# A change to a kernel

A Trainium2 kernel in raw Bass. Each change is traced through the code before it is run; then its result is given, and at the end why.

## The inputs

From the reference program:

~~~python
kernel_name = 'mk_vit_tower_d1_tok_img256_r4_248e32'
~~~

The reference program's inputs, by name, type and shape:

~~~text
x: float32 [32, 64, 64, 64]
L0_tok_ln_q_w: float32 [64]
L0_tok_ln_q_b: float32 [64]
L0_tok_Wq: float32 [64, 64]
L0_tok_ln_kv_w: float32 [64]
L0_tok_ln_kv_b: float32 [64]
L0_tok_Wkv: float32 [128, 64]
L0_tok_proj_w: float32 [64, 64]
L0_tok_proj_b: float32 [64]
L0_attn_Wx: float32 [64, 128]
L0_attn_bx: float32 [128]
L0_attn_Wbc: float32 [64, 256]
L0_attn_bbc: float32 [256]
L0_attn_Wd: float32 [64, 128]
L0_attn_bd: float32 [128]
L0_attn_Wy: float32 [128, 64]
L0_attn_by: float32 [64]
L0_ffn_w1s: float32 [255, 64]
L0_ffn_b1s: float32 [255]
L0_ffn_w2s: float32 [255, 64, 64]
L0_ffn_b2s: float32 [255, 64]
~~~

## The kernel

This version passes the check below. Parts that the changes do not touch are left out, as marked.

~~~python
import numpy as np
import concourse.bass as bass
from concourse import mybir
from contextlib import ExitStack
F32 = mybir.dt.float32
F32R = mybir.dt.float32r
ALU = mybir.AluOpType
ACT = mybir.ActivationFunctionType
AX = mybir.AxisListType
P = 128
B, C, HW = 32, 64, 64
S = 4
# ... lines 13 to 18 left out
TILES = B // 2
CH = 512
# ... lines 21 to 27 left out
def front(nc, ctx, banks, x):
    f = {}
    for slot, parts in ((1, (("w_p", (4, N_ST), F32), ("w_d", (2, N_ST), F32), ("w_y", (C,), F32), ("b_p", (5,), F32), ("top_d", (1,), F32), ("top", (1,), F32),
                             ("eps", (1,), F32), ("part_above", (2,), F32), ("xn2", (2, TOK), F32), ("mag", (2 * TOK,), F32), ("decay", (2, 2 * TOK), F32),
                             ("om", (2, 2 * TOK), F32))),
                        (2, (("w1", (256,), F32), ("b1", (256,), F32), ("b1_rest", (256,), F32), ("b1_part", (2, 256), BF16),
                             ("b1_sum", (256,), BF16), ("sq2", (TOK,), F32), ("r2", (TOK,), F32), ("drive", (2 * TOK,), F32), ("states", (2 * TOK,), F32),
                             ("y", (2 * TOK,), F32))),
                        (0, (("lg", (2, 8, 256), F32),))):
        at = 0
        for name, shape, dt in parts:
# ... lines 39 to 49 left out
    f["proj"] = banks.enter_context(nc.psum_tensor("s_proj", [P, 2, CH], F32))
# ... lines 51 to 57 left out
def half(b):
    return slice(C * b, C * b + C)
def tokenizer(nc, ctx, A, h1, avg, cen, x, f):
    def sb(name, shape, dt=F32):
        return ctx.enter_context(nc.sbuf_tensor(name, shape, dt))
    def bank(name):
        return ctx.enter_context(nc.psum_tensor(name, [P, CH], F32))
    def sem(name):
        return ctx.enter_context(nc.semaphore(name))
# ... lines 67 to 109 left out
    EPS_SET, AVERAGE, PARTS, FOLDED = 1, 2, 5, 6
# ... lines 111 to 123 left out
    block = ctx.enter_context(nc.Block(no_gpsimd_drain=True))
# ... lines 125 to 133 left out
    def _(pool):
        g = nc.gpsimd
        n = [0]
        def step(ins):
            ins.then_inc(masks, 1)
            n[0] += 1
            pool.wait_ge(masks, n[0])
        def band(view, fill_outside, lo_base, lo_pat, lo_mul, hi_base, hi_pat, hi_mul):
            step(g.affine_select(out=view, in_=view, compare_op=ALU.is_ge, fill=fill_outside, base=lo_base,
                                 pattern=lo_pat, channel_multiplier=lo_mul))
            step(g.affine_select(out=view, in_=view, compare_op=ALU.is_ge, fill=fill_outside, base=hi_base,
                                 pattern=hi_pat, channel_multiplier=hi_mul))
# ... lines 146 to 150 left out
        step(g.affine_select(out=cen[:, :], in_=cen[:, :], compare_op=ALU.not_equal, fill=1.0, base=0,
                             pattern=[[-1, P]], channel_multiplier=1))
# ... lines 153 to 209 left out
    b_p2, b_d, b_l2 = f["proj"], f["bank_delta"], f["bank_ln2"]
# ... lines 211 to 467 left out
    def _(v):
        d = nc.vector
        def slot(n):
# ... lines 471 to 525 left out
        def shift_scores(t):
# ... lines 527 to 529 left out
            for h in range(2):
                d.tensor_tensor(hs(b_s, h), hs(b_s, h), hb(mx, h), ALU.subtract).then_inc(done["scores_shifted"], 1)
# ... lines 532 to 537 left out
        def scale_exps(t):
# ... lines 539 to 541 left out
            d.tensor_tensor(b_s[:, :], b_s[:, :], rkv[:, :], ALU.mult).then_inc(done["exps_scaled"], 1)
# ... lines 543 to 547 left out
        def weigh(t):
# ... lines 549 to 554 left out
            for h in range(2):
                d.tensor_tensor(hs(a_sb, h), hs(b_s, h), hb(rc, h), ALU.mult).then_inc(done["weights"], 1)
        def q_var(t):
# ... lines 558 to 560 left out
            d.scalar_tensor_tensor(rq[:, :], rq[:, :], -1.0, b_x[:, TOK:2 * TOK], ALU.mult, ALU.add).then_inc(done["q_var"], 1)
        def q_scale(t):
# ... lines 563 to 568 left out
            d.tensor_tensor(qs[:, :], b_x[:, 0:TOK], rq[:, :], ALU.mult).then_inc(done["q_scaled"], 1)
# ... lines 570 to 576 left out
        def zero_front():
# ... lines 578 to 582 left out
            d.memset(f["top"][:, :], DELTA_TOP).then_inc(zeroed, 1)
            d.memset(f["w1"][:, NODES:256], 0.0).then_inc(zeroed, 1)
        def delta_limit():
            v.wait_ge(f["is_loaded"], FRONT_LOADS)
            d.tensor_scalar(f["top_d"][:, :], f["b_p"][:, 3:4], -1.0, DELTA_TOP, ALU.mult, ALU.add).then_inc(f["is_negated"], 1)
        def bias_parts():
            b1, rest, part, above, total, parts = (f[n] for n in "b1 b1_rest b1_part part_above b1_sum is_parts".split())
# ... lines 590 to 592 left out
            d.scalar_tensor_tensor(rest[:, :], part[:, 0, :], above[:, 0:1], b1[:, :], ALU.mult, ALU.add).then_inc(parts, 1)
            v.wait_ge(parts, 2)
            d.tensor_copy(part[:, 1, :], rest[:, :]).then_inc(parts, 1)
            v.wait_ge(parts, 3)
            d.scalar_tensor_tensor(rest[:, :], part[:, 1, :], above[:, 1:2], rest[:, :], ALU.mult, ALU.add).then_inc(parts, 1)
            v.wait_ge(parts, 4)
            d.tensor_copy(total[:, :], rest[:, :]).then_inc(parts, 1)
        def normalise_first(i):
            v.wait_ge(f["is_rstd2"], i + 1)
            d.tensor_tensor(f["xn2"][:, i, :], b_l2[:, 0:TOK], f["r2"][:, :], ALU.mult).then_inc(f["is_norm2"], 1)
        def scan_first():
# ... lines 604 to 606 left out
            d.scalar_tensor_tensor(two(om[:, 0, :]), b_p2[:, :, 0:TOK], b_p[:, 1:2], two(om[:, 0, :]), ALU.add, ALU.mult).then_inc(f["is_gated"], 1)
            v.wait_ge(f["is_gated"], 1)
            d.scalar_tensor_tensor(two(drive[:, :]), b_p2[:, :, TOK:2 * TOK], b_p[:, 0:1], two(om[:, 0, :]), ALU.add, ALU.mult).then_inc(f["is_driven"], 1)
            v.wait_ge(f["is_driven"], 1)
            v.wait_ge(f["is_decayed"], 1)
            for b in range(2):
                s = slice(TOK * b, TOK * b + TOK)
                d.tensor_tensor_scan(states[:, s], decay[:, 0, s], drive[:, s], 0.0, ALU.mult, ALU.add).then_inc(f["is_scanned"], 1)
            v.wait_ge(f["is_scanned"], 2)
            v.wait_ge(f["is_proj_c"], 1)
            d.scalar_tensor_tensor(two(y[:, :]), b_p2[:, :, 0:TOK], b_p[:, 2:3], two(states[:, :]), ALU.add, ALU.mult).then_inc(f["is_gated_y"], 1)
        for t in range(TILES + 4):
            first = t == TILES + 2
# ... lines 620 to 657 left out
    def _(pe):
        mm = nc.tensor.matmul
# ... lines 660 to 771 left out
        def centre_first(i):
# ... lines 773 to 777 left out
            mm(b_l2[:, 0:TOK], cen[:, :], h1[:, TOK * i:TOK * i + TOK], start=True, stop=True).then_inc(f["is_centred2"], 1)
        def variance_first(i):
            pe.wait_ge(f["is_squared2"], i + 1)
            mm(b_l2[:, TOK:2 * TOK], avg[:, :], f["sq2"][:, :], start=True, stop=True).then_inc(f["is_var2"], 1)
# ... lines 782 to 854 left out
I32 = mybir.dt.int32
U32 = mybir.dt.uint32
NODES = 255
LEVELS = 8
NT = TILES * 4
ROW = 144
UNITS = 12
GRP = 32
BLK = 128
TOKENS = B * TOK
# ... lines 865 to 878 stand in the diff
        return ctx.enter_context(nc.semaphore("r_" + name))
    w_p, w_d, w_y, b_p, top_d, top, w1, b1_sum, eps = (f[n] for n in "w_p w_d w_y b_p top_d top w1 b1_sum eps".split())
    sq2, r2, xn2, mag, drive, states, y, decay, om, lg = (f[n] for n in "sq2 r2 xn2 mag drive states y decay om lg".split())
    sq3, r3 = (sb(n, [P, TOK]) for n in ("sq3", "r3"))
    xn3, h2 = (sb(n, [P, 2, TOK]) for n in ("xn3", "h2"))
    pay = sb("pay", [P, 2, QC, ROW])
    bits = sb("bits", [P, 2, LEVELS - 1, QC])
    pw = sb("pw", [P, 2, QC, 2])
    right, left = (sb(n, [P, QC]) for n in ("right", "left"))
    grp = sb("grp", [P, QC])
# ... lines 889 to 891 left out
    base = sb("base", [P, 2, GRP])
    rank, slot, slot_i = sb("rank", [P, QC, GRP]), sb("slot", [P, QC]), sb("slot_i", [P, 2, QC], I32)
    fill = sb("fill", [P, ROW])
    ones, block_no, row_at = sb("ones", [GRP, LATE]), sb("block_no", [GRP, LATE]), sb("row_at", [1, EARLY])
    upto, next_less = sb("upto", [GRP, GRP]), sb("next_less", [GRP, GRP])
    count, count_i = sb("count", [1, GRP]), sb("count_i", [GRP, 1], I32)
    full, used, rest, blocks, block_end, free_blocks, lead, lead_step = (sb(n, [GRP, 1]) for n in
        ("full", "used", "rest", "blocks", "block_end", "free_blocks", "lead", "lead_step"))
    ended = sb("ended", [GRP, LATE])
    at_block, lead_row = sb("at_block", [1, LATE]), sb("lead_row", [1, LATE])
    def bank(name, n=1):
        return banks.enter_context(nc.psum_tensor("s_" + name, [P, n, CH], F32))
    b_p2, b_d, b_l2, b_g = f["proj"], f["bank_delta"], f["bank_ln2"], bank("logits", 2)
    b_l3, b_t = (bank(n)[:, 0, :] for n in ("ln3", "turn"))
    consts, filled, table, wt_ready = (sem(n) for n in "consts filled table wt_ready".split())
    parts, centred2, squared2, var2, ln2, rstd2, norm2, proj_bx, proj_c, proj_d = (f["is_" + n] for n in
        "parts centred2 squared2 var2 ln2 rstd2 norm2 proj_bx proj_c proj_d".split())
    below_top, exp_delta, softplus, decayed, one_minus, gated, driven, scanned, gated_y = (f["is_" + n] for n in
        "below_top exp_delta softplus decayed one_minus gated driven scanned gated_y".split())
    centred3, squared3, var3, ln3, rstd3, norm3 = (sem(n + "3") for n in "centred squared var ln rstd norm".split())
    y_out, h2_ready = sem("y_out"), sem("h2_ready")
    h_rows, h_kept, x_rows, x_kept, logits, logits_kept = (sem(n) for n in "h_rows h_kept x_rows x_kept logits logits_kept".split())
    chosen, magnitudes, grouped, hot_ready, ranked, ranks_used, rank_hot, slotted, slots_ready, weights, steps, tables_ready = (sem(n) for n in
        "chosen magnitudes grouped hot_ready ranked ranks_used rank_hot slotted slots_ready weights steps tables_ready".split())
    table_part, table_sum = sem("table_part"), sem("table_sum")
    COUNTED, FLOORED, LEADS, ENDED = (1, 5), (2, 6), 7, (4, 10)
# ... lines 918 to 924 stand in the diff
    table_loads, late = [0], {}
    @block.sync
    def _(sp):
        n = 0
        def ld(dst, src):
            nonlocal n
            sp.dma_start(dst, src).then_inc(table, 16)
            n += 16
        sp.wait_ge(consts, CONST_ALL)
        spare = rows_d[SPARE * BLK:SPARE * BLK + BLK, :]
        sp.dma_start(spare, fill[:, :]).then_inc(filled, 16)
        sp.wait_ge(filled, 16)
        heads = rows_d[0:SPARE * BLK, :].rearrange("(g r) c -> g (r c)", g=GRP)
        pads = spare[0:BLK - 1, :].rearrange("(o r) c -> o (r c)", o=1)
        sp.dma_start(heads[:, 0:(BLK - 1) * ROW], pads.broadcast_to([GRP, (BLK - 1) * ROW])).then_inc(filled, 16)
        w2 = A["w2T"]
        for l in range(6):
            k, side = l // 2, l % 2
            n0, cn = 2 ** l - 1, 2 ** l
            if l == 5:
                ld(wt[half(side), :, k + 1, :], w2[:, n0:n0 + cn, :])
                continue
            r = GRP // cn
            for v in range(cn):
                ld(wt[half(side), v * r:(v + 1) * r, k + 1, :], w2[:, n0 + v:n0 + v + 1, :].broadcast_to([C, r, C]))
        for side in range(2):
            ld(wt[half(side), :, 4, :], w2[:, 63:127, :].rearrange("d (g u) o -> d g u o", u=2)[:, :, side, :])
# ... lines 952 to 969 stand in the diff
    def _(pool):
        g = nc.gpsimd
        n = [0]
        def step(ins):
            ins.then_inc(consts, 1)
            n[0] += 1
            pool.wait_ge(consts, n[0])
        step(g.memset(ident[:, :], 0.0))
        step(g.affine_select(out=ident[:, :], in_=ident[:, :], compare_op=ALU.not_equal, fill=1.0, base=0, pattern=[[-1, P]], channel_multiplier=1))
        step(g.memset(hot[:, QC, :], 0.0))
        step(g.iota(group_no[:, :], pattern=[[1, GRP]], base=0, channel_multiplier=0, allow_small_or_imprecise_dtypes=True))
        step(g.iota(region[:, :], pattern=[[REG * BLK, GRP]], base=BLK - 1, channel_multiplier=0, allow_small_or_imprecise_dtypes=True))
        step(g.iota(base[:, 0, :], pattern=[[REG * BLK, GRP]], base=BLK - 1, channel_multiplier=0, allow_small_or_imprecise_dtypes=True))
        step(g.memset(tri[:, :], 1.0))
        step(g.affine_select(out=tri[:, :], in_=tri[:, :], compare_op=ALU.is_ge, fill=0.0, base=-1, pattern=[[1, P]], channel_multiplier=-1))
# ... lines 985 to 992 stand in the diff
        step(g.memset(upto[:, :], 1.0))
        step(g.affine_select(out=upto[:, :], in_=upto[:, :], compare_op=ALU.is_ge, fill=0.0, base=0, pattern=[[1, GRP]], channel_multiplier=-1))
# ... lines 995 to 1000 stand in the diff
        def done(ins):
            ins.then_inc(weights, 1)
            m[0] += 1
            return ins
        def path_weights(c):
            if not live(c):
                return
            q = c % 2
            pool.wait_ge(magnitudes, 2 * c + 2)
            if c > 1:
                pool.wait_ge(scattered[c % 2], 16 * QC * (c // 2))
            u = lambda k: pay[:, q, :, P0 + 6 + k]
            done(g.iota(pay[:, q, :, ID0:ID0 + 1].bitcast(I32), pattern=[[P, QC], [0, 1]], base=P * QC * c, channel_multiplier=1))
            done(g.tensor_tensor(u(1), pw[:, q, :, 0], bits[:, q, 5, :], ALU.mult))
            done(g.tensor_tensor(right[:, :], pw[:, q, :, 1], bits[:, q, 5, :], ALU.mult))
            pool.wait_ge(weights, m[0])
            done(g.tensor_tensor(u(0), pw[:, q, :, 0], u(1), ALU.subtract))
            done(g.tensor_tensor(left[:, :], pw[:, q, :, 1], right[:, :], ALU.subtract))
            done(g.tensor_tensor(u(5), right[:, :], bits[:, q, 6, :], ALU.mult))
            pool.wait_ge(weights, m[0])
            done(g.tensor_tensor(u(4), right[:, :], u(5), ALU.subtract))
            done(g.tensor_tensor(u(3), left[:, :], bits[:, q, 6, :], ALU.mult))
# ... lines 1023 to 1025 left out
        def scatter(c, k):
            if not live(c):
                return
            if k == 0:
                pool.wait_ge(slots_ready, c + 1)
                pool.wait_ge(h_kept, 2 * c + 2)
                pool.wait_ge(x_kept, 2 * c + 2)
            if c < EARLY_CHUNKS - 1:
                if k == 1:
                    pool.wait_ge(decayed, 2 * (c + 2) + 2)
                if k == 2:
                    pool.wait_ge(x_kept, 2 * (c + 1) + 1)
# ... lines 1038 to 1045 left out
            g.indirect_dma_start(rows_d, bass.IndirectOffsetOnAxis(ap=slot_i[:, c % 2, k:k + 1], axis=0), pay[:, c % 2, k, :], None).then_inc(scattered[c % 2], 16)
# ... lines 1047 to 1054 left out
    def _(act):
        a = nc.scalar
        def square2(c, k):
# ... lines 1058 to 1063 left out
            a.activation(sq2[:, :], b_l2[:, 0:TOK], ACT.Square).then_inc(squared2, 1)
        def log_var2(c, k):
# ... lines 1066 to 1071 left out
            a.activation(r2[:, :], b_l2[:, TOK:2 * TOK], ACT.Ln, bias=eps[:, :]).then_inc(ln2, 1)
# ... lines 1073 to 1077 left out
        def delta_kept(c, k):
# ... lines 1079 to 1084 left out
            a.activation(mag[:, :], b_d[:, :], ACT.Relu, scale=-1.0, bias=top_d[:, :]).then_inc(below_top, 1)
        def delta_exp(c, k):
# ... lines 1087 to 1089 left out
            a.activation(mag[:, :], mag[:, :], ACT.Exp, scale=-1.0, bias=top[:, :]).then_inc(exp_delta, 1)
# ... lines 1091 to 1111 left out
        def residual(c, k):
# ... lines 1113 to 1119 left out
            a.activation(h2[:, i % 2, :], b_p2[:, 0, TOK:2 * TOK], ACT.Identity, bias=b_p[:, 4:5]).then_inc(h2_ready, 1)
        def square3(c, k):
# ... lines 1122 to 1127 left out
            a.activation(sq3[:, :], b_l3[:, 0:TOK], ACT.Square).then_inc(squared3, 1)
        def log_var3(c, k):
# ... lines 1130 to 1135 left out
            a.activation(r3[:, :], b_l3[:, TOK:2 * TOK], ACT.Ln, bias=eps[:, :]).then_inc(ln3, 1)
# ... lines 1137 to 1143 left out
        def keep_h(c, k):
# ... lines 1145 to 1147 left out
            if c > 1:
                act.wait_ge(scattered[c % 2], 16 * QC * (c // 2))
            a.activation(turned_rows(c, k, H0), b_t[:, 0:TOK].rearrange("p (f b c) -> p f b c", f=2, b=2), ACT.Copy).then_inc(h_kept, 1)
        def keep_x(c, k):
# ... lines 1152 to 1154 left out
            if c > 1:
                act.wait_ge(scattered[c % 2], 16 * QC * (c // 2))
            a.activation(turned_rows(c, k, X0), b_t[:, 0:TOK].rearrange("p (f b c) -> p f b c", f=2, b=2), ACT.Copy).then_inc(x_kept, 1)
        def keep_logits(c, k, b):
# ... lines 1159 to 1164 left out
            a.activation(lg[:, c % 2, n:n + 2, :], b_g[:, b, :].rearrange("p (f n) -> p f n", f=2), ACT.Copy).then_inc(logits_kept, 1)
        def path_mags(c):
# ... lines 1167 to 1170 left out
            if c > 1:
                act.wait_ge(scattered[c % 2], 16 * QC * (c // 2))
# ... lines 1173 to 1212 left out
    def _(v):
        d = nc.vector
        two = lambda a: a.rearrange("p (b t) -> p b t", b=2)
        def normalise2(c, k):
# ... lines 1217 to 1223 left out
            d.tensor_tensor(xn2[:, i % 2, :], b_l2[:, 0:TOK], r2[:, :], ALU.mult).then_inc(norm2, 1)
        def gate(c, k):
# ... lines 1226 to 1230 left out
            d.scalar_tensor_tensor(two(om[:, i % 2, :]), b_p2[:, :, 0:TOK], b_p[:, 1:2], two(om[:, i % 2, :]), ALU.add, ALU.mult).then_inc(gated, 1)
        def drive_in(c, k):
# ... lines 1233 to 1236 left out
            d.scalar_tensor_tensor(two(drive[:, :]), b_p2[:, :, TOK:2 * TOK], b_p[:, 0:1], two(om[:, i % 2, :]), ALU.add, ALU.mult).then_inc(driven, 1)
        def scan(c, k):
# ... lines 1239 to 1243 left out
            for b in range(2):
                s = slice(TOK * b, TOK * b + TOK)
                d.tensor_tensor_scan(states[:, s], decay[:, i % 2, s], drive[:, s], 0.0, ALU.mult, ALU.add).then_inc(scanned, 1)
        def gate_y(c, k):
# ... lines 1248 to 1254 left out
            d.scalar_tensor_tensor(two(y[:, :]), b_p2[:, :, 0:TOK], b_p[:, 2:3], two(states[:, :]), ALU.add, ALU.mult).then_inc(gated_y, 1)
        def normalise3(c, k):
# ... lines 1257 to 1263 left out
            d.tensor_tensor(xn3[:, i % 2, :], b_l3[:, 0:TOK], r3[:, :], ALU.mult).then_inc(norm3, 1)
        def level(c, l):
            q, s = c % 2, 2 ** (LEVELS - 1 - l) - 1
            if l < 5:
                d.tensor_scalar(bits[:, q, l, :], lg[:, q, :, l], 0.0, float(2 ** (4 - l)), ALU.is_gt, ALU.mult).then_inc(chosen, 1)
# ... lines 1269 to 1286 left out
        def one_hot(c):
# ... lines 1288 to 1292 left out
            if c == 0:
                v.wait_ge(consts, CONST_ROUTE)
            else:
                v.wait_ge(ranked, c)
            d.tensor_tensor(hot[:, 0:QC, :], grp[:, :].rearrange("p (n o) -> p n o", o=1).broadcast_to([P, QC, GRP]),
                            group_no[:, :].rearrange("p (o g) -> p o g", o=1).broadcast_to([P, QC, GRP]), ALU.is_equal).then_inc(hot_ready, 1)
        def slots(c):
# ... lines 1300 to 1303 left out
            d.tensor_tensor(rank[:, :, :], b_t[:, 0:QC * GRP].rearrange("p (n g) -> p n g", g=GRP),
                            base[:, q, :].rearrange("p (o g) -> p o g", o=1).broadcast_to([P, QC, GRP]), ALU.add).then_inc(ranks_used, 1)
            d.tensor_tensor(base[:, 1 - q, :], b_t[:, QC * GRP:(QC + 1) * GRP], base[:, q, :], ALU.add).then_inc(ranks_used, 1)
            v.wait_ge(ranks_used, 2 * c + 2)
            d.tensor_tensor(rank[:, :, :], rank[:, :, :], hot[:, 0:QC, :], ALU.mult).then_inc(rank_hot, 1)
            v.wait_ge(rank_hot, c + 1)
            if c > 1:
                v.wait_ge(scattered[c % 2], 16 * QC * (c // 2))
            d.tensor_reduce(slot[:, :], rank[:, :, :], AX.X, ALU.add).then_inc(slotted, 1)
            v.wait_ge(slotted, c + 1)
            d.tensor_copy(slot_i[:, q, :], slot[:, :]).then_inc(slots_ready, 1)
        n = [0]
        def step(ins):
            ins.then_inc(steps, 1)
            n[0] += 1
            v.wait_ge(steps, n[0])
        def count_rows():
            d.tensor_tensor(count[:, :], base[0:1, 0, :], region[0:1, :], ALU.subtract).then_inc(table_part, 1)
# ... lines 1322 to 1326 left out
        def ends_early():
            v.wait_ge(table_part, FLOORED[0])
            d.tensor_scalar(free_blocks[:, :], full[:, :], -1.0, float(REG), ALU.mult, ALU.add).then_inc(table_part, 1)
            v.wait_ge(table_sum, SUMMED[0])
            step(d.tensor_copy(block_end[:, :], b_d[0:GRP, ENDS]))
            d.tensor_scalar(ended[:, 0:EARLY], block_no[:, 0:EARLY], block_end[:, :], None, ALU.is_ge).then_inc(table_part, 1)
# ... lines 1333 to 1335 left out
        def table_early():
            v.wait_ge(table_sum, ROWS_READY[0])
            d.tensor_copy(gid[0:1, 0:EARLY], b_d[0:1, 288:288 + EARLY]).then_inc(tables_ready, 1)
            d.scalar_tensor_tensor(row0[0:1, 0:EARLY], b_d[0:1, 320:320 + EARLY], float(BLK), row_at[:, :], ALU.mult, ALU.add).then_inc(tables_ready, 1)
# ... lines 1340 to 1348 left out
        def ends_late():
            v.wait_ge(table_sum, ROWS_READY[0])
            d.tensor_scalar(free_blocks[:, :], blocks[:, :], -1.0, float(REG), ALU.mult, ALU.add).then_inc(table_part, 1)
# ... lines 1352 to 1354 left out
            d.tensor_copy(lead_step[:, :], b_t[0:GRP, LEAD]).then_inc(table_part, 1)
        def table_late():
            v.wait_ge(table_sum, ROWS_READY[1])
            d.tensor_scalar(gid[0:1, EARLY:NBLK], b_t[0:1, 0:LATE], float(GRP - 1), None, ALU.min).then_inc(tables_ready, 1)
# ... lines 1359 to 1361 left out
            d.scalar_tensor_tensor(row0[0:1, EARLY:NBLK], at_block[:, :], float(BLK), lead_row[:, :], ALU.mult, ALU.add).then_inc(tables_ready, 1)
# ... lines 1363 to 1394 left out
    def _(pe):
        mm = nc.tensor.matmul
        def centre2(c, k):
# ... lines 1398 to 1402 left out
            mm(b_l2[:, 0:TOK], cen[:, :], h1[:, TOK * i:TOK * i + TOK], start=True, stop=True).then_inc(centred2, 1)
        def spread2(c, k):
# ... lines 1405 to 1407 left out
            mm(b_l2[:, TOK:2 * TOK], avg[:, :], sq2[:, :], start=True, stop=True).then_inc(var2, 1)
# ... lines 1409 to 1437 left out
        def project_y(c, k):
# ... lines 1439 to 1441 left out
            if 2 * c + k == 0:
                pe.wait_ge(consts, CONST_LN)
# ... lines 1444 to 1446 left out
            mm(b_p2[:, 0, TOK:2 * TOK], ident[:, :], h1[:, TOK * i:TOK * i + TOK], start=False, stop=True).then_inc(y_out, 1)
        def turn_h(c, k):
# ... lines 1449 to 1452 left out
            if i == 0:
                pe.wait_ge(consts, CONST_LN)
            if k == 1:
                pe.wait_ge(x_kept, i)
# ... lines 1457 to 1470 left out
        def centre3(c, k):
# ... lines 1472 to 1477 left out
            mm(b_l3[:, 0:TOK], cen[:, :], h2[:, i % 2, :], start=True, stop=True).then_inc(centred3, 1)
        def spread3(c, k):
# ... lines 1480 to 1482 left out
            mm(b_l3[:, TOK:2 * TOK], avg[:, :], sq3[:, :], start=True, stop=True).then_inc(var3, 1)
        def score(c, k):
# ... lines 1485 to 1490 left out
            else:
                pe.wait_ge(parts, 5)
                pe.wait_ge(consts, CONST_ROUTE)
# ... lines 1494 to 1499 left out
        def ranks(c):
            if not live(c):
                return
            pe.wait_ge(hot_ready, c + 1)
            pe.wait_ge(x_kept, 2 * c + 2)
            flat = hot[:, :, :].rearrange("p n g -> p (n g)")
            n = (QC + 1) * GRP
            mm(b_t[:, 0:n], tri[:, :], flat, start=True, stop=False)
            for s in range(1, QC + 1):
                j = mm(b_t[:, GRP * s:n], one[:, :], flat[:, 0:n - GRP * s], start=False, stop=s == QC)
            j.then_inc(ranked, 1)
        def turn_count(last, bank):
            pe.wait_ge(table_part, COUNTED[last])
            if not last:
                pe.wait_ge(consts, CONST_TABLE)
                pe.wait_ge(below_top, 2 * CHN)
            else:
                pe.wait_ge(slots_ready, CHN)
            mm(bank[0:GRP, COUNT], count[:, :], ones[0:1, 0:1], start=True, stop=True).then_inc(table_sum, 1)
        def sum_early():
            pe.wait_ge(table_part, FLOORED[0])
            mm(b_d[0:GRP, ENDS], upto[:, :], full[:, :], start=True, stop=True).then_inc(table_sum, 1)
        def rows_early():
            pe.wait_ge(table_part, ENDED[0])
            mm(b_d[0:1, 288:288 + EARLY], ones[:, 0:1], ended[:, 0:EARLY], start=True, stop=True)
            mm(b_d[0:1, 320:320 + EARLY], free_blocks[:, :], ended[:, 0:EARLY], start=True, stop=True).then_inc(table_sum, 1)
        def sum_late():
            pe.wait_ge(table_part, LEADS)
            mm(b_t[0:GRP, ENDS], upto[:, :], blocks[:, :], start=True, stop=True)
            mm(b_t[0:GRP, LEAD], next_less[:, :], lead[:, :], start=True, stop=True).then_inc(table_sum, 1)
        def rows_late():
# ... lines 1531 to 1534 left out
            mm(b_t[0:1, 2 * LATE:3 * LATE], lead[0:1, 0:1], ones[0:1, :], start=False, stop=True).then_inc(table_sum, 1)
# ... lines 1536 to 1539 left out
        for t in range(2, CHN + 3):
# ... lines 1541 to 1543 left out
            if early:
                turn_count(0, b_d)
            turn_h(t - 3, 1)
            project_c(t - 2, 1)
            spread2(t - 1, 1)
            turn_x(t - 3, 1)
            project_y(t - 2, 1)
            score(t - 2, 0)
            if early:
                sum_early()
            centre3(t - 2, 1)
            project_bx(t - 1, 0)
            centre2(t, 0)
            spread3(t - 2, 1)
# ... lines 1558 to 1564 stand in the diff
            project_y(t - 1, 0)
            turn_h(t - 2, 0)
            project_d(t, 0)
# ... lines 1568 to 1609 stand in the diff
        with eng.Fori(PEELED, TURNS - ahead) as k:
            for j in range(TURN):
                step(k, j)
        for m in range(PAIRS - TURN * ahead, PAIRS + skew):
            step(m // TURN, m % TURN)
    @block.sync
    def _(sp):
# ... lines 1617 to 1623 stand in the diff
        sp.wait_ge(tables_ready, 2)
        for q in range(2):
            sp.wait_ge(scattered[q], 16 * QC * EARLY_CHUNKS // 2)
        for i in range(ROWS):
            load(0, i)
        sp.wait_ge(tables_ready, 4)
        for q in range(2):
            sp.wait_ge(scattered[q], 8 * NT)
        with sp.Fori(1, TURNS) as k:
            for i in range(ROWS):
                load(k, i)
# ... lines 1635 to 1658 stand in the diff
                q = k if j >= 3 else k - 1
                if due(q):
                    v.wait_ge(written[i], 16 * q)
                    v.wait_ge(written[i + 1], 16 * q)
                d.tensor_tensor(orow[:, i:i + 2, :], rb[:, 0:P].rearrange("p (b c) -> p b c", b=2), rows[:, i:i + 2, H0:H0 + C], ALU.add).then_inc(back_kept, 1)
            if there(m - 2):
# ... lines 1665 to 1689 stand in the diff
                n = (j + 1) % TURN
                q = k if j + 1 < TURN else k + 1
# ... lines 1692 to 1778 stand in the diff
            i = b % ROWS
            pool.wait_ge(rows_in[i], 16 * (b // ROWS + 1))
# ... lines 1781 to 1787 stand in the diff
                                         bounds_check=TOKENS - 1, oob_is_err=False).then_inc(written[i], 16)
        for i in range(ROWS):
            pool.wait_ge(written[i], 16 * TURNS)
def program(nc, A, out):
    rows_d = nc.dram_tensor("rows_by_group", ((SPARE + 1) * BLK, ROW), F32, kind="Internal").ap()
    with ExitStack() as top:
        h1, avg, cen = (top.enter_context(nc.sbuf_tensor(n, [P, w], F32)) for n, w in (("h1", TILES * TOK), ("avg", P), ("cen", P)))
        x = top.enter_context(nc.sbuf_tensor("x_px", [P, NX, PIX], F32))
        banks = ExitStack()
# ... lines 1797 to 1808 stand in the diff
        return [node]
    return [node] + preorder(2 * node + 1, level + 1) + preorder(2 * node + 2, level + 1)
_INS = ["x", "L0_attn_Wy", "L0_attn_by", "L0_ffn_b2s"]
def kernel(**inputs):
    import concourse.bacc as bacc
    from concourse.bass_utils import run_bass_kernel_spmd
    arrays = {n: np.ascontiguousarray(inputs[n]) for n in _INS}
    order = preorder()
    tok_weights = np.concatenate([np.asarray(inputs["L0_tok_" + n]) for n in ("Wq", "Wkv", "proj_w")]).T
    tok_vectors = np.stack([np.asarray(inputs["L0_tok_" + n]) for n in ("ln_q_w", "ln_q_b", "ln_kv_w", "ln_kv_b", "proj_b")], axis=1)
    arrays["tok_in"] = np.tile(np.concatenate([tok_weights, tok_vectors], axis=1), (2, 1))
# ... lines 1820 to 1825 left out
    A = {n: nc.dram_tensor("in_" + n, a.shape, mybir.dt.from_np(a.dtype), kind="ExternalInput").ap() for n, a in arrays.items()}
    out = nc.dram_tensor("out", (TOKENS, C), F32, kind="ExternalOutput").ap()
    program(nc, A, out)
    r = run_bass_kernel_spmd(nc, [{"in_" + n: a for n, a in arrays.items()}], core_ids=[0])
    return r.results[0]["out"].reshape(B, TOK, C)
~~~

## The check

Each version is built for the chip and then run in the instruction-level simulator with its race detector on. The run must end, and the outputs must be finite and agree with the reference within bounds. A version can fail by a data race, a semaphore race, a deadlock, NaN or inf, wrong values, a read of memory that it has not written, or a refusal by the build. The simulator fills memory that was never written with NaN and refuses most reads of bytes that still belong to an earlier tile.

## Change 1, to the kernel above

~~~diff
--- before.py
+++ after.py
@@ -865,14 +865,15 @@
 NBLK = (TOKENS + GRP * (BLK - 1)) // BLK
 NBLK += -NBLK % 8
 X0, P0, H0, ID0 = 0, 64, 76, 140
-KT, BIAS_EVEN, BIAS_ODD, PATH0 = 6, 0, 7, 96
+KT, PATH0 = 6, 96
+PARTS, PART_STEP, PATH_COLS = 3, 48, 144
 REG = TOKENS // BLK + 1
 SPARE = GRP * REG
 CHN, QC = TILES // 2, 8
 EARLY_CHUNKS = CHN - 2
 EARLY = 16
 LATE = NBLK - EARLY
-def scan_and_route(nc, ctx, banks, A, h1, avg, cen, f, wt, gid, row0, ident, rows_d):
+def scan_and_route(nc, ctx, banks, A, h1, avg, cen, f, wt, gid, row0, ident, mixing, rows_d):
     def sb(name, shape, dt=F32):
         return ctx.enter_context(nc.sbuf_tensor("r_" + name, shape, dt))
     def sem(name):
@@ -918,7 +919,7 @@
     COLUMN, SUMMED, ROWS_READY = (1, 4), (2, 5), (3, 6)
     scattered = [sem(f"scattered{q}") for q in range(2)]
     block = ctx.enter_context(nc.Block(no_gpsimd_drain=True))
-    CONST_LN, CONST_ROUTE, CONST_ALL, CONST_TABLE = 2, 9, 13, 21
+    CONST_LN, CONST_ROUTE, CONST_ALL, CONST_TABLE, CONST_MIX = 2, 9, 12, 20, 26
     COUNT, ENDS, LEAD = (slice(448 + i, 449 + i) for i in range(3))
     def live(c):
         return 0 <= c < CHN
@@ -952,18 +953,18 @@
             for m in range(2):
                 ld(wt[half(side), :, 5 + m, :], w2[:, 127:255, :].rearrange("d (g u) o -> d g u o", u=4)[:, :, 2 * m + side, :])
         b2 = A["L0_ffn_b2s"]
-        for first, slot in ((PATH0, BIAS_EVEN), (PATH0 + UNITS, BIAS_ODD)):
-            for l in range(6):
-                n0, cn = 2 ** l - 1, 2 ** l
-                r = GRP // cn
-                q = first + l
-                ld(wt[q:q + 1, :, slot, :].rearrange("q (v r) o -> q v r o", r=r),
+        for l in range(6):
+            n0, cn = 2 ** l - 1, 2 ** l
+            r = GRP // cn
+            for q in range(l, l + PARTS * PART_STEP - PART_STEP + 1, PART_STEP):
+                ld(wt[q:q + 1, :, 0, :].rearrange("q (v r) o -> q v r o", r=r),
                    b2[n0:n0 + cn, :].rearrange("(q v r) o -> q v r o", q=1, r=1).broadcast_to([1, cn, r, C]))
-            for l, per in ((6, 2), (7, 4)):
-                n0, cn = 2 ** l - 1, 2 ** l
-                for u in range(per):
-                    q = first + (6 if l == 6 else 8) + u
-                    ld(wt[q:q + 1, :, slot, :], b2[n0:n0 + cn, :].rearrange("(q g u) o -> q g u o", q=1, u=per)[:, :, u, :])
+        for l, per in ((6, 2), (7, 4)):
+            n0, cn = 2 ** l - 1, 2 ** l
+            for u in range(per):
+                q = (6 if l == 6 else 8) + u
+                ld(wt[q:q + 2 * PART_STEP + 1:PART_STEP, :, 0, :],
+                   b2[n0:n0 + cn, :].rearrange("(q g u) o -> q g u o", q=1, u=per)[:, :, u, :].broadcast_to([PARTS, GRP, C]))
         sp.wait_ge(filled, 32)
         table_loads[0] = n
     @block.gpsimd
@@ -985,8 +986,7 @@
         step(g.memset(one[:, :], 1.0))
         step(g.memset(fill[:, :], 0.0))
         step(g.iota(fill[:, ID0:ID0 + 1].bitcast(I32), pattern=[[0, 1]], base=TOKENS, channel_multiplier=0))
-        step(g.memset(wt[:, :, BIAS_EVEN, :], 0.0))
-        step(g.memset(wt[:, :, BIAS_ODD, :], 0.0))
+        step(g.memset(wt[:, :, 0, :], 0.0))
         step(g.memset(ones[:, :], 1.0))
         step(g.iota(block_no[:, :], pattern=[[1, LATE]], base=0, channel_multiplier=0, allow_small_or_imprecise_dtypes=True))
         step(g.iota(row_at[:, :], pattern=[[BLK, EARLY]], base=BLK - 1, channel_multiplier=0, allow_small_or_imprecise_dtypes=True))
@@ -995,6 +995,13 @@
         step(g.memset(next_less[:, :], 0.0))
         step(g.affine_select(out=next_less[:, :], in_=next_less[:, :], compare_op=ALU.not_equal, fill=-1.0, base=0, pattern=[[-1, GRP]], channel_multiplier=1))
         step(g.affine_select(out=next_less[:, :], in_=next_less[:, :], compare_op=ALU.not_equal, fill=1.0, base=-1, pattern=[[-1, GRP]], channel_multiplier=1))
+        select, ident_b, path_w = mixing
+        step(g.memset(select[:, :, :], 0.0))
+        for k in range(PARTS):
+            step(g.affine_select(out=select[:, :, :], in_=select[:, :, :], compare_op=ALU.not_equal, fill=1.0, base=PART_STEP * k,
+                                 pattern=[[1, UNITS], [0, C]], channel_multiplier=-1))
+        step(g.tensor_copy(ident_b[:, :], ident[:, :]))
+        step(g.memset(path_w[:, :, :], 0.0))
         for q in range(2):
             g.memset(pay[:, q, :, ID0 + 1:ROW], 0.0)
         m = [0]
@@ -1558,7 +1565,8 @@
             project_d(t - 1, 1)
             spread2(t, 0)
             project_c(t - 1, 0)
-            ranks(t - 3)
+            if t - 3 < CHN - 1:
+                ranks(t - 3)
             if early:
                 rows_early()
             score(t - 2, 1)
@@ -1568,42 +1576,43 @@
             project_bx(t - 1, 1)
             centre3(t - 1, 0)
             turn_x(t - 2, 0)
+        late["ranks"] = lambda: ranks(CHN - 1)
         late["turn_count"], late["sum"], late["rows"] = lambda: turn_count(1, b_t), sum_late, rows_late
     scan_done = {"b_p2": (h2_ready, 2 * CHN), "b_d": (tables_ready, 2), "b_l2": (norm2, 2 * CHN), "b_g": (logits_kept, 4 * CHN), "b_l3": (norm3, 2 * CHN)}
-    return block, (tables_ready, scattered, table, table_loads[0], late, scan_done, (b_p2, b_d, b_l2, b_g, b_l3, b_t))
-def mix_blocks(nc, ctx, block, routed, wt, gid, row0, ident, rows_d, out_d):
+    return block, (tables_ready, scattered, table, table_loads[0], late, scan_done, (consts, CONST_MIX), (b_p2, b_d, b_l2, b_g, b_l3))
+def mix_blocks(nc, ctx, block, routed, wt, gid, row0, ident, mixing, rows_d, out_d):
     def sb(name, shape, dt=F32):
         return ctx.enter_context(nc.sbuf_tensor(name, shape, dt))
     def sem(name):
         return ctx.enter_context(nc.semaphore(name))
-    ROWS, RING = 16, 4
+    ROWS, RING, SPLITS = 16, 4, 4
     PAIRS, TURN = NBLK // 2, ROWS // 2
     TURNS, PEELED = NBLK // ROWS, 2
+    HALF = UNITS // 4
+    select, ident_b, path_w = mixing
     rows = sb("m_rows", [P, ROWS, ROW])
-    xs = sb("m_xs", [P, RING, UNITS, C])
-    xsT = sb("m_xsT", [P, RING, KT, P])
+    x_twice = sb("m_x_twice", [P, 2, 2 * P])
+    partsT = sb("m_partsT", [P, SPLITS, 2 * P])
+    xsT = sb("m_xsT", [P, 2, KT, 2 * P])
     w_cur = sb("m_w_cur", [P, RING, KT + 1, C])
-    path_w = sb("m_path_w", [P, TURN, P])
-    biasT = sb("m_biasT", [P, 2, P])
     oT = sb("oT", [P, 2, P])
     orow = sb("orow", [P, ROWS, C])
-    tables_ready, scattered, table, table_loads, late, scan_done, (b_p2, b_d, b_l2, b_g, b_l3, b_t) = routed
-    turned = [[b_p2[:, 0, :], b_p2[:, 1, :]], [b_d, b_l2]]
-    ob = [b_g[:, i, :] for i in range(2)]
-    rb, pb = b_l3, b_t
+    tables_ready, scattered, table, table_loads, late, scan_done, (consts, CONST_MIX), (b_p2, b_d, b_l2, b_g, b_l3) = routed
+    spread_to = [b.rearrange("p a n -> p (a n)") for b in (b_p2[:, :, :], b_g[:, :, :])]
+    ob, xb, rb = b_d, b_l2, b_l3
     PATHS = slice(PATH0, PATH0 + 2 * UNITS)
-    def path_bank(m):
-        return rb if isinstance(m, int) and m < 2 else pb
-    scaled, turned_a, turned_b, turned_p, kept_a, kept_b, kept_p, w_kept, mixed, mixed_kept, back, back_kept, weighed = (sem("m_" + n) for n in
-        "scaled turned_a turned_b turned_p kept_a kept_b kept_p w_kept mixed mixed_kept back back_kept weighed".split())
+    def rest(j, k):
+        return path_w[:, j, PART_STEP * k:PART_STEP * k + 2 * UNITS]
+    def top_half(a):
+        return a.bitcast(BF16).rearrange("p (n t) -> p n t", t=2)[:, :, 1]
+    scaled, x_turned, turned, x_kept, parts_kept, split, spreads, w_kept, mixed, mixed_kept, back, back_kept, weighed = (sem("m_" + n) for n in
+        "scaled x_turned turned x_kept parts_kept split spreads w_kept mixed mixed_kept back back_kept weighed".split())
     rows_in = [sem(f"m_rows_in{i}") for i in range(ROWS)]
     written = [sem(f"m_written{i}") for i in range(ROWS)]
     def due(n):
         return not isinstance(n, int) or n > 0
     def there(m):
         return not isinstance(m, int) or 0 <= m < PAIRS
-    def by_scalar(m):
-        return isinstance(m, int) and m < TURN
     def steps_of(eng, step, skew, ahead=0):
         for m in range(-ahead, PEELED * TURN):
             step(m // TURN, m % TURN)
@@ -1617,7 +1626,6 @@
         def load(k, i):
             b = ROWS * k + i
             if due(b - ROWS + 1):
-                sp.wait_ge(scaled, b - ROWS + 1)
                 sp.wait_ge(written[i], 16 * k)
             r = sp.value_load(row0[0:1, b:b + 1] if isinstance(b, int) else row0[0:1, bass.ds(b, 1)], min_val=0, max_val=SPARE * BLK)
             sp.dma_start(rows[:, i, :], rows_d[bass.ds(r, BLK), :]).then_inc(rows_in[i], 16)
@@ -1635,24 +1643,27 @@
     @block.vector
     def _(v):
         d = nc.vector
-        d.memset(biasT[:, :, :], 0.0).then_inc(kept_p, 1)
         def step(k, j):
             m = TURN * k + j
-            for h in range(2):
-                if there(m):
-                    b, i = 2 * m + h, 2 * j + h
-                    v.wait_ge(weighed, m + 1)
-                    if due(b - RING + 1):
-                        v.wait_ge(turned_a, b - RING + 1)
-                        v.wait_ge(turned_b, b - RING + 1)
-                    d.tensor_tensor(xs[:, i % RING, :, :], rows[:, i, X0:X0 + C].rearrange("p (o c) -> p o c", o=1).broadcast_to([P, UNITS, C]),
-                                    path_w[:, j, PATH0 + UNITS * h:PATH0 + UNITS * h + UNITS].rearrange("p (u o) -> p u o", o=1).broadcast_to([P, UNITS, C]), ALU.mult).then_inc(scaled, 1)
-                if there(m - 1) and not (h and by_scalar(m - 1)):
-                    b, i = 2 * m - 2 + h, (2 * j - 2 + h) % ROWS
-                    v.wait_ge(turned_b, b + 1)
-                    if due(m - 2):
-                        v.wait_ge(mixed, m - 2)
-                    d.tensor_copy(xsT[:, i % RING, 4:KT, :], turned[h][1][:, 0:2 * P].rearrange("p (u n) -> p u n", u=2)).then_inc(kept_b, 2 if by_scalar(m - 1) else 1)
+            if there(m + 1):
+                n = (j + 1) % TURN
+                v.wait_ge(weighed, m + 2)
+                d.tensor_tensor(rest(n, 1), rest(n, 2), top_half(rest(n, 2)), ALU.subtract).then_inc(split, 1)
+                v.wait_ge(split, 2 * m + 3)
+                d.tensor_tensor(rest(n, 0), rest(n, 1), top_half(rest(n, 1)), ALU.subtract).then_inc(split, 1)
+            if isinstance(m, int) and m == 0:
+                late["slots"]()
+                late["count_rows"]()
+            if there(m - 1):
+                p, i = m - 1, (j - 1) % 2
+                v.wait_ge(x_kept, 2 * p + 2)
+                if due(p - 1):
+                    v.wait_ge(mixed, p - 1)
+                for h in range(2):
+                    v.wait_ge(spreads, 2 * p + h + 1)
+                    x2 = x_twice[:, i, :].rearrange("p (o n) -> p o n", o=1).broadcast_to([P, HALF, 2 * P])
+                    d.tensor_tensor(xsT[:, i, HALF * h:HALF * h + HALF, :], spread_to[h][:, 0:HALF * 2 * P].rearrange("p (u n) -> p u n", u=HALF), x2,
+                                    ALU.mult).then_inc(scaled, 1)
             if there(m - 3):
                 i = (2 * j - 6) % ROWS
                 v.wait_ge(back, m - 2)
@@ -1665,25 +1676,23 @@
                 v.wait_ge(mixed, m - 1)
                 if due(m - 3):
                     v.wait_ge(back, m - 3)
-                d.tensor_copy(oT[:, j % 2, :], ob[j % 2][:, 0:P]).then_inc(mixed_kept, 1)
+                d.tensor_copy(oT[:, j % 2, :], ob[:, 0:P]).then_inc(mixed_kept, 1)
             if not isinstance(m, int):
                 return
-            if m == 0:
-                late["slots"]()
-                late["count_rows"]()
             if m == 1:
                 late["floor"]()
             if m == 2:
                 late["ends"]()
             if m == 3:
                 late["table"]()
-        steps_of(v, step, 3)
+        steps_of(v, step, 3, 1)
     @block.scalar
     def _(act):
         a = nc.scalar
         act.preload_act_table_set("gelu_and_others")
         act.wait_ge(table, table_loads)
         act.wait_ge(tables_ready, 2)
+        act.wait_ge(consts, CONST_MIX)
         def step(k, j):
             m = TURN * k + j
             if there(m + 1):
@@ -1692,87 +1701,88 @@
                 for i in (2 * n, 2 * n + 1):
                     act.wait_ge(rows_in[i], 16 * (q + 1))
                 if due(m + 1 - TURN):
-                    act.wait_ge(turned_p, m + 2 - TURN)
+                    act.wait_ge(turned, m + 2 - TURN)
                 a.activation(path_w[:, n, PATHS].rearrange("p (b u) -> p b u", b=2), rows[:, 2 * n:2 * n + 2, P0:P0 + UNITS], ACT.Gelu).then_inc(weighed, 1)
             if isinstance(m, int) and m == -1:
                 late["path_mags"]()
-            if isinstance(m, int) and 2 * m == EARLY:
-                act.wait_ge(tables_ready, 4)
-            for h in range(2):
-                if there(m):
-                    b, i = 2 * m + h, 2 * j + h
+            if there(m):
+                act.wait_ge(x_turned, m + 1)
+                if due(m - 1):
+                    act.wait_ge(scaled, 2 * m - 2)
+                for g in range(2):
+                    a.activation(x_twice[half(g), j % 2, :], xb[0:C, 0:2 * P], ACT.Copy).then_inc(x_kept, 1)
+                act.wait_ge(turned, m + 1)
+                if due(m - SPLITS + 1):
+                    act.wait_ge(mixed, m - SPLITS + 1)
+                a.activation(partsT[:, j % SPLITS, :], xb[:, 2 * P:4 * P], ACT.Copy).then_inc(parts_kept, 1)
+            if there(m - 1):
+                for h in range(2):
+                    b, i = 2 * m - 2 + h, 2 * j - 2 + h
+                    if isinstance(b, int) and b == EARLY:
+                        act.wait_ge(tables_ready, 4)
                     g = act.value_load(gid[0:1, b:b + 1] if isinstance(b, int) else gid[0:1, bass.ds(b, 1)], min_val=0, max_val=GRP - 1)
-                    if due(m - 1):
-                        act.wait_ge(mixed, m - 1)
-                    a.activation(w_cur[:, i % RING, :, :], wt[:, bass.ds(g, 1), h:h + KT + 1, :].rearrange("p o k c -> p (o k) c"), ACT.Copy).then_inc(w_kept, 1)
-                    act.wait_ge(turned_a, b + 1)
-                    kept = a.activation(xsT[:, i % RING, 0:4, :], turned[h][0][:, :].rearrange("p (u n) -> p u n", u=4), ACT.Copy)
-                    if h and by_scalar(m):
-                        act.wait_ge(turned_b, b + 1)
-                        kept = a.activation(xsT[:, i % RING, 4:KT, :], turned[h][1][:, 0:2 * P].rearrange("p (u n) -> p u n", u=2), ACT.Copy)
-                    kept.then_inc(kept_a, 1)
-            if there(m):
-                act.wait_ge(turned_p, m + 1)
-                if due(m - 1):
-                    act.wait_ge(mixed, m - 1)
-                if isinstance(m, int) and m < 2:
-                    act.wait_ge(kept_p, 1)
-                a.activation(biasT[PATHS, j % 2, :], path_bank(m)[PATHS, 0:P], ACT.Copy).then_inc(kept_p, 1)
-        steps_of(act, step, 2, 1)
+                    if due(m - 2):
+                        act.wait_ge(mixed, m - 2)
+                    a.activation(w_cur[:, i % RING, :, :], wt[:, bass.ds(g, 1), 0:KT + 1, :].rearrange("p o k c -> p (o k) c"), ACT.Copy).then_inc(w_kept, 1)
+        steps_of(act, step, 1, 1)
     @block.tensor
     def _(pe):
         mm = nc.tensor.matmul
         def step(k, j):
             m = TURN * k + j
-            if isinstance(m, int):
-                if m == 1:
-                    late["turn_count"]()
-                if m == 2:
-                    late["sum"]()
-                if m == 3:
-                    late["rows"]()
-            for h in range(2):
-                if there(m):
-                    b, i = 2 * m + h, 2 * j + h
-                    pe.wait_ge(scaled, b + 1)
-                    if due(b - 1):
-                        pe.wait_ge(kept_a, b - 1)
-                    for u in range(4):
-                        t = nc.tensor.transpose(turned[h][0][:, P * u:P * u + P], xs[:, i % RING, 2 * u:2 * u + 2, :].rearrange("p a c -> p (a c)"), ident[:, :])
-                    t.then_inc(turned_a, 1)
-                    if due(b - 1):
-                        pe.wait_ge(kept_b, b - 1)
-                    for u in range(2):
-                        t = nc.tensor.transpose(turned[h][1][:, P * u:P * u + P], xs[:, i % RING, 8 + 2 * u:10 + 2 * u, :].rearrange("p a c -> p (a c)"), ident[:, :])
-                    t.then_inc(turned_b, 1)
+            if there(m - 1):
+                p, i = m - 1, (j - 1) % SPLITS
+                pe.wait_ge(parts_kept, p + 1)
+                for h in range(2):
+                    if due(p):
+                        pe.wait_ge(scaled, 2 * p - 1 + h)
+                    for u in range(HALF):
+                        pair = 2 * (HALF * h + u)
+                        t = mm(spread_to[h][:, 2 * P * u:2 * P * u + 2 * P], select[:, pair:pair + 2, :].rearrange("p n c -> p (n c)"), top_half(partsT[:, i, :]),
+                               start=True, stop=True)
+                    t.then_inc(spreads, 1)
             if there(m):
                 pe.wait_ge(weighed, m + 1)
-                pe.wait_ge(kept_p, m + 1)
-                if isinstance(m, int) and m < EARLY // 2:
-                    mm(path_bank(m)[PATHS, 0:P], path_w[:, j, PATHS], ident[:, :], start=True, stop=True).then_inc(turned_p, 1)
-                else:
-                    nc.tensor.transpose(pb[:, 0:P], path_w[:, j, :], ident[:, :]).then_inc(turned_p, 1)
-            if there(m - 1):
-                i = (2 * j - 2) % RING
-                pe.wait_ge(kept_a, 2 * m)
-                pe.wait_ge(kept_b, 2 * m)
-                pe.wait_ge(kept_p, m + 1)
-                pe.wait_ge(w_kept, 2 * m)
-                if due(m - 2):
-                    pe.wait_ge(mixed_kept, m - 2)
+                if due(m):
+                    pe.wait_ge(x_kept, 2 * m)
+                for h in range(2):
+                    t = nc.tensor.transpose(xb[0:C, P * h:P * h + P], rows[:, 2 * j + h, X0:X0 + C], ident[:, :])
+                t.then_inc(x_turned, 1)
+                if isinstance(m, int) and m == 0:
+                    late["ranks"]()
+                pe.wait_ge(split, 2 * m + 2)
+                if due(m):
+                    pe.wait_ge(parts_kept, m)
+                for h in range(2):
+                    t = mm(xb[:, 2 * P + P * h:3 * P + P * h], top_half(path_w[:, j, UNITS * h:UNITS * h + P]), ident_b[:, :], start=True, stop=True)
+                t.then_inc(turned, 1)
+            if there(m - 3):
+                pe.wait_ge(mixed_kept, m - 2)
+                if due(m - 3):
+                    pe.wait_ge(back_kept, m - 3)
+                nc.tensor.transpose(rb[:, 0:P], oT[:, (j - 1) % 2, :], ident[:, :]).then_inc(back, 1)
+            if there(m - 2):
+                p, i = m - 2, (2 * j - 4) % RING
+                pe.wait_ge(scaled, 2 * p + 2)
+                pe.wait_ge(w_kept, 2 * p + 2)
+                if due(p):
+                    pe.wait_ge(mixed_kept, p)
                 for u in range(KT + 1):
                     for h in range(2):
-                        data = biasT[:, (j + 1) % 2, :] if u == KT * h else xsT[:, i + h, u - 1 + h, :]
-                        t = mm(ob[(j + 1) % 2][C * h:C * h + C, 0:P], w_cur[:, i + h, u, :], data, start=u == 0, stop=u == KT)
+                        data = xsT[:, (j - 2) % 2, u - 1, P * h:P * h + P] if u else partsT[:, (j - 2) % SPLITS, P * h:P * h + P]
+                        t = mm(ob[C * h:C * h + C, 0:P], w_cur[:, i + h, u, :], data, start=u == 0, stop=u == KT)
                 t.then_inc(mixed, 1)
-            if there(m - 2):
-                pe.wait_ge(mixed_kept, m - 1)
-                if due(m - 2):
-                    pe.wait_ge(back_kept, m - 2)
-                nc.tensor.transpose(rb[:, 0:P], oT[:, j % 2, :], ident[:, :]).then_inc(back, 1)
+            if not isinstance(m, int):
+                return
+            if m == 1:
+                late["turn_count"]()
+            if m == 2:
+                late["sum"]()
+            if m == 3:
+                late["rows"]()
         for signal, n in scan_done.values():
             pe.wait_ge(signal, n)
-        steps_of(pe, step, 2)
+        steps_of(pe, step, 3)
     @block.gpsimd
     def _(pool):
         for b in range(NBLK):
@@ -1781,7 +1791,7 @@
             pool.wait_ge(back_kept, b // 2 + 1)
             if b // 2 + 4 < PAIRS:
                 if b % 2 == 0:
-                    pool.wait_ge(turned_b, b + 8)
+                    pool.wait_ge(turned, b // 2 + 5)
                 else:
                     pool.wait_ge(mixed, b // 2 + 3)
             nc.gpsimd.indirect_dma_start(out_d, bass.IndirectOffsetOnAxis(ap=rows[:, i, ID0:ID0 + 1].bitcast(I32), axis=0), orow[:, i, :], None,
@@ -1797,12 +1807,14 @@
         f = front(nc, top, banks, x)
         with ExitStack() as ctx:
             tokenizer(nc, ctx, A, h1, avg, cen, x, f)
-        wt = top.enter_context(nc.sbuf_tensor("wt", [P, GRP, KT + 2, C], F32))
+        wt = top.enter_context(nc.sbuf_tensor("wt", [P, GRP, KT + 1, C], F32))
         gid, row0 = (top.enter_context(nc.sbuf_tensor(n, [1, P], I32)) for n in ("gid", "row0"))
         ident = top.enter_context(nc.sbuf_tensor("ident", [P, P], F32))
+        mixing = [top.enter_context(nc.sbuf_tensor("m_" + n, shape, dt)) for n, shape, dt in
+                  (("select", [P, UNITS, C], BF16), ("ident_b", [P, P], BF16), ("path_w", [P, 8, PATH_COLS], F32))]
         with ExitStack() as ctx:
-            block, routed = scan_and_route(nc, ctx, banks, A, h1, avg, cen, f, wt, gid, row0, ident, rows_d)
-            mix_blocks(nc, ctx, block, routed, wt, gid, row0, ident, rows_d, out)
+            block, routed = scan_and_route(nc, ctx, banks, A, h1, avg, cen, f, wt, gid, row0, ident, mixing, rows_d)
+            mix_blocks(nc, ctx, block, routed, wt, gid, row0, ident, mixing, rows_d, out)
             banks.close()
 def preorder(node=0, level=0):
     if level == LEVELS - 1:
~~~

### Trace

1. Hunks in order.
 - Constants: `PARTS, PART_STEP, PATH_COLS = 3, 48, 144`.
 - `CONST_ALL` becomes 12, `CONST_TABLE` 20, and `CONST_MIX` 26 is new.
 - Bias rows go to `wt` slot 0 on partitions q, q+48 and q+96.
 - Pool loses one memset of `wt`. It gains `select`, `ident_b` and the `path_w` clear.
 - The last `ranks` moves to `late["ranks"]`.
 - `mix_blocks` drops `xs` and `biasT`, and gains `x_twice`, `partsT`, `split` and `spreads`. Banks are b_p2 and b_g for spreading, b_d for `ob`, b_l2 for `xb` and b_l3 for `rb`.
 - `load` loses its `scaled` wait.
 - The vector, scalar and tensor steps are rebuilt, and Pool's wait changes to `turned`.
 - `wt` shrinks to 7 slots, and `mixing` is allocated.

2. Pool counts: ident 2, hot 3, group_no 4, region 5, base 6, tri 8, one 9, fill 11, wt 12, ones/block_no/row_at 15, upto 17, next_less 20, select 21 then 24, ident_b 25, path_w 26. All constants match. `act.wait_ge(consts, CONST_MIX)` precedes the first Gelu, so the gap columns and `select` are ready before any dependent use.

3. Bias rows: `range(l, l + 97, 48)` gives l, l+48, l+96. The second loop's destination is [3, 32, 64], with a source broadcast to the same shape. The number of loads stays 24 (18 + 6). The weights occupy slots 1 to 6, so `0:KT + 1` reads all seven slots written. The clear of slot 0 precedes the loads through `CONST_ALL`.

4. Are the split and the selection numerically right? Columns 96:120 hold the weights, 48:72 the first remainder and 0:24 the second. `UNITS * h` shifts the window by 12, so row 48k+u holds unit u of block h. Rows 12 to 47, and the matching rows later, meet zero rows in `wt` and in `select`. The fill is 1 where 48k + u = p. Three bf16 truncations cover the float32 mantissa. The values hold.

5. Space: `wt` frees 32·64·4 = 8192 bytes; `xs` frees 12288 and `biasT` 1024. Added are `partsT` 4096, `x_twice` 2048, `select` 1536, `ident_b` 256 and 512 more for `path_w`. The sum falls. Each spread output is 256 fp32, at 0, 256 and 512, so none crosses a 2 KiB bank.

6. Deadlock at the start? Vector step -1 waits `weighed` 1 and raises `split` to 2. PE step 0 transposes x, runs `ranks`, then needs `split` 2. Vector step 0 raises `split` to 4 before `late["slots"]`, which waits for that `ranks`. PE step 1 ends with `turn_count`, after `count_rows` in vector step 0; floor, sum, ends and rows follow in steps 1 to 3. ACT asks for `tables_ready` 4 only at b = 16, in step 9, or through row loads for pair 8 in step 7. No cycle appears.

7. Middle trip, m = 10. PE spreads pair 9 after `parts_kept` 10 and `scaled` 18 and 19. Mixing pair 8 needs `scaled` 18, `w_kept` 18 and `mixed_kept` 8. Vector step 9 gives scaled 18 and copies pair 7, so mixed_kept is 8. `back` for pair 7 reads `oT[(j - 1) % 2]`, the slot written in step 9. At the tail, PE step PAIRS+2 emits the last `back`, which vector step PAIRS+2 consumes. Counts agree.

8. Buffer reuse. `x_twice` waits `scaled` 2m-2, so pair m-2 is finished. `xsT` waits `mixed` p-1, so pair p-2 is finished. `partsT` waits `mixed` m-3, so pair m-4 is finished. `path_w` waits `turned`. The dropped `scaled` wait in `load` is covered: `written[i]` follows `back_kept`, whose `back` follows the x transposes of that pair in PE order.

9. Bank b_l2 holds two things: `xb[0:C, 0:256]`, the turned x, and `xb[:, 256:512]`, the turned weight parts. The x side is `t.then_inc(x_turned, 1)`, after which ACT runs two copies of `xb[0:C, 0:2 * P]` and raises `x_kept`. After the x transposes PE waits only
 `pe.wait_ge(split, 2 * m + 2)` and `if due(m): pe.wait_ge(parts_kept, m)`,
 then writes `xb[:, 2 * P + P * h:...]` on all 128 partitions. Does either wait cover the x copies of pair m?

10. `split` 2m+2 is raised in vector step m-1, at its head, before that step's `x_kept` wait for pair m-2. It says nothing of x copies for m. `parts_kept` m comes from ACT's parts copy of pair m-1, which ACT issues before the x copies of m. ACT's own `act.wait_ge(turned, m + 1)` stands after the x copies and orders the wrong direction. With m = 1, PE needs split 4 and parts_kept 1; both can be true while ACT is reading pair 1's x. At m = 0, `ranks` lies between but waits on routing signals, none of them the x copies of mixing.

11. The columns differ, so no value is overwritten. The Trainium skill's PSUM page, however, makes a bank × 32-partition quadrant the unit: a TensorE write and a ScalarE read there at once raise a collision even at disjoint columns. The ACT reads are in quadrants 0 and 1, and the PE writes cover quadrants 0 to 3. The removed code kept to that unit: early pairs wrote only `path_bank(m)[PATHS, 0:P]`, partitions 96 and up, while table work used partitions 0:32 of b_t.

12. The reverse pair, x transposes of m against ACT's parts read of m-1, is closed: the same PE step first runs `pe.wait_ge(parts_kept, p + 1)` with p = m-1. The spread banks close through `scaled`, `ob` through `mixed_kept`, and `rb` through `back_kept`. So the one open pair is x copy against parts matmul.

13. Operands: both matmul inputs for parts and spread are bf16; outputs are fp32. Vector multiplies one PSUM input by one SBUF input, which the PSUM page permits. The ACT copy to partitions 64:128 from 0:64 starts on quadrant boundaries; the Trainium skill does not say it is refused.

14. Weighing: data flow, counts and space all hold. The unordered same-bank access in b_l2 recurs in every pair, and split is normally ready early, so overlap is likely. The residual doubt is whether the detector counts disjoint columns of one bank; the check names bank conflicts. The forecast is a data race in b_l2.

Verdict before the run: it fails with a data race (chance of passing: 32 in 100).

### Result

The version failed with a data race.

~~~text
PsumBankConflict: PSUM bank conflict (core 0): Activation READ(s_ln2) and the earlier PE WRITE(s_ln2) both use PSUM bank 3, partitions 0-31, and nothing orders them: the earlier instruction is PE instruction #1815 and engine Activation is only synchronized with PE instructions through #1804.
Prior Instruction I-10144 :  PE Matmult out=[dt.float32@s_ln2_set+384:[[512, 128], [1, 128]]] in=[dt.bfloat16@m_ident_b_set:[[128, 128], [1, 128]], dt.bfloat16@m_path_w_set+25:[[2304, 128], [2, 128]]] start_tensor_calc=True stop_tensor_calc=True tile_size=(128, 128) tile_position=(0, 0)  update:S[m_turned]++1
Current Instruction I-8549 : ACT Activation wait:S[m_x_turned]>=1 out=[dt.float32@m_x_twice_set:[[512, 64], [1, 256]]] in=[dt.float32@s_ln2_set:[[512, 64], [1, 256]], 0, 1, 0] func=ActivationFunctionType.Copy  update:S[m_x_kept]++1
~~~

## Trying a fix

Steps 9 to 12 of the trace already found this fault: PE #1815 is the second parts matmul of pair 0 (`s_ln2` at 384, `path_w` at 25), while `m_x_turned` >= 1 orders the ACT copy only after #1804. The matmuls need `x_kept` at 2m + 2.

~~~diff
--- before.py
+++ after.py
@@ -1752,4 +1752,5 @@
                     late["ranks"]()
                 pe.wait_ge(split, 2 * m + 2)
+                pe.wait_ge(x_kept, 2 * m + 2)
                 if due(m):
                     pe.wait_ge(parts_kept, m)
~~~

ACT raises `x_kept` twice per pair, so 2m + 2 covers both copies of pair m before bank b_l2 is written again. Those copies need `x_turned` m + 1, raised earlier in the same PE step, and `scaled` 2m - 2, which rests on PE step m - 1, so no cycle appears. At m = 0 the wait stands after `ranks`, so the routing can proceed. The space is unchanged. A second fault behind the first, likely in the moved table work, is the remaining risk. Chance of passing: 83 in 100.

The patched version passed the check.

The run confirms that the wait for both x copies closes the conflict and that no deadlock or second fault shows; the patched version was not run on a chip. It cures the fault. It gives up the overlap of pair m's parts matmuls with ACT's Gelu of pair m + 1 and its x copies. For m > 0 `pe.wait_ge(x_kept, 2 * m)` is redundant in the patched version, since PE step m - 1 has already waited for that count. The second `parts_kept` wait was redundant before the patch too, since the same step first runs `pe.wait_ge(parts_kept, p + 1)` with p = m - 1. No other printed place needs mending.

## Why change 1 failed

The Trainium skill's PSUM page gives the deciding rule: two engines must not access one bank and 32-partition quadrant at the same time. In the mixing before the change `b_l2` held only `turned[1][1]`. Its reads were covered before PE wrote it again, by `kept_a` for the first eight pairs, where ACT read it, and by `kept_b` for the later pairs.

A chip is exposed too: that page reports measured collisions and wrong read data where such accesses overlap. Whether they overlap here was not run.

The trace in hindsight. Steps 9 to 11 decided it. Step 10 worked m = 1, and its remark that `ranks` adds no such wait at m = 0 fits the pair reported.

Step 7 is false in "`scaled` 18 and 19". `pe.wait_ge(scaled, 2 * p - 1 + h)` with p = 9 gives 17 and 18. A wait for 19 would need pair 9's own first multiply, which the code does not ask for.

The result settles the doubt in step 14: the checker does count disjoint columns of one bank. Step 14 is also false in "the check names bank conflicts": the text of the check names data races but no bank conflict. The patched version passed, which fits step 12's finding of one open pair and step 6's finding of no cycle.

To carry over. When two engines use one PSUM bank in the same 32-partition quadrant, check that each access, read or write, is ordered against every access of the other engine there, whatever columns the two touch.
